# A change to a kernel

A Trainium2 kernel in raw Bass. Each change is traced through the code before it is run; then its result is given, and at the end why.

## The inputs

From the reference program:

~~~python
kernel_name = 'mk_adj_resnorm_d4_adj_r2_6e0825'
~~~

The reference program's inputs, by name, type and shape:

~~~text
x: float32 [8, 1024, 64]
adj: float32 [1024, 1024]
L0_gnn_H: float32 [1024, 64]
L0_gnn_W: float32 [64, 64]
L0_gnn_W_ind: float32 [64, 64]
L0_gnn_a_node: float32 [64]
L0_gnn_a_gn: float32 [64]
L0_gnn_a_ge: float32 [64]
L0_gnn_fcW: float32 [64, 128]
L0_gnn_fcb: float32 [128]
L0_gnn_av: float32 [128]
L1_gnn_Wh: float32 [8, 64, 128]
L1_gnn_bh: float32 [8, 128]
L1_gnn_W_out: float32 [1024, 64]
L1_gnn_b_out: float32 [64]
L2_gnn_intervention_value: float32 [1, 64]
L2_gnn_W1: float32 [64, 128]
L2_gnn_b1: float32 [64]
L2_gnn_W2: float32 [64, 64]
L2_gnn_b2: float32 [64]
L3_gnn_W: float32 [64, 64]
L3_gnn_a: float32 [128]
~~~

## The kernel

This version passes the check below. Parts that the changes do not touch are left out, as marked.

~~~python
from contextlib import ExitStack
import numpy as np
import concourse.bass as bass
from concourse import mybir
F32 = mybir.dt.float32
F16 = mybir.dt.float16
BF16 = mybir.dt.bfloat16
I32 = mybir.dt.int32
ACT = mybir.ActivationFunctionType
ALU = mybir.AluOpType
AX = mybir.AxisListType
P = 128
B, N, D = 8, 1024, 64
NT = N // P
HEADS, HID = 8, 128
E = 64
HALF = 512
NEG = -1.0e30
LOWEST = -3.0e38
SPLIT = 4096.0
LN_PEAK = 10.397207708
EPS = 1e-5
FREE = 1
# ... lines 24 to 26 left out
    def sb(self, name, shape, dt=F32):
        return self.ctx.enter_context(self.nc.sbuf_tensor(self.tag + name, shape, dt))
# ... lines 29 to 38 left out
def cols(i, width=P):
    return slice(i * width, (i + 1) * width)
def apart(eng, c):
    eng.sem_inc(c["passed"], 1)
# ... lines 43 to 106 left out
def l0_prepare(nc, w, X, st):
    with ExitStack() as ctx:
# ... lines 109 to 140 left out
        S = {k: m.sem("l0_" + k) for k in (
            "projected", "slope", "lrelu", "h_copied", "masked", "nmax", "alpha_exp", "alpha_inv", "alpha", "alphaT_ps",
            "alphaT", "agg_ps", "agg", "agg_exp", "agg_relu", "he", "edge_ps", "q", "Tse", "beta_t", "beta32",
            "beta_hi", "beta", "se_ps", "c_lg", "c_max", "c_sub", "c_exp", "c_sum", "c_inv", "c_inv2", "c_ready",
            "cT_ps", "cT_hi", "batch")}
        with nc.Block() as block:
# ... lines 147 to 185 left out
                    dve.tensor_tensor(out=lg[:, :], in0=psN[:, :], in1=lg[:, :], op=ALU.max).then_inc(S["lrelu"], 1)
# ... lines 187 to 275 left out
            def _(pe):
                pe.sem_inc(S["projected"], FREE)
                ident = st["ident"]
# ... lines 279 to 344 left out
                    dve.tensor_scalar(out=st["neg"][:, t, :], in0=adj[:, t % 2, :], scalar1=0.0, scalar2=NEG,
                                      op0=ALU.is_equal, op1=ALU.mult).then_inc(deg_part, 1)
# ... lines 347 to 395 left out
        S = {k: m.sem("edge_" + k) for k in ("beta", "coef", "v", "exp", "relu", "elu", "y", "summed", "g")}
# ... lines 397 to 512 left out
        S = {k: m.sem("comb_" + k) for k in ("staged", "tr", "indT", "fc", "tanh", "diff", "w", "w1", "gN", "d", "d2", "d3", "x")}
# ... lines 514 to 518 left out
                    pool.tensor_copy(indb[:, :, :], IND[:, :, b, :]).then_inc(S["staged"], 1)
                    pool.tensor_copy(gb[:, :], gT[:, b, :]).then_inc(S["staged"], 1)
# ... lines 521 to 593 left out
BIAS, SCALE_P, SCALE_N, WOUT = HID, HID + 1, HID + 2, HID + 3
def l1_prepare(nc, w, c, X, st):
    with ExitStack() as ctx:
# ... lines 597 to 604 left out
        S = {k: m.sem("l1p_" + k) for k in ("x_hi", "x_lo", "m_ps", "m_abs", "m_max", "pow2", "inv", "scale", "ms",
                                            "m_hi", "m_lo", "mask", "xt_ps", "xt_act", "xt_dve")}
        XP, M12, tab = st["XP"], st["M12"], st["tab"]
        with nc.Block() as block:
# ... lines 609 to 616 left out
            def _(dve):
# ... lines 618 to 622 left out
                dve.scalar_tensor_tensor(out=xp[:, :, D:2 * D], in0=x, scalar=SPLIT, in1=xp[:, :, 0:D],
                                         op0=ALU.mult, op1=ALU.subtract).then_inc(S["x_lo"], 1)
                dve.wait_ge(S["m_abs"], 1)
                dve.tensor_reduce(out=top[:, 0, :], in_=Ms[:, :, :], axis=AX.X, op=ALU.max).then_inc(S["m_abs"], 1)
# ... lines 627 to 633 left out
                dve.reciprocal(top[:, 3, :], top[:, 2, :]).then_inc(S["inv"], 1)
                dve.wait_ge(loaded, 16 * 6)
                dve.tensor_copy(tab[:, :, BIAS], bh[:, :]).then_inc(S["scale"], 1)
                dve.tensor_scalar(out=tab[:, :, SCALE_P], in0=top[:, 2, :], scalar1=2.0 ** -20, scalar2=None,
                                  op0=ALU.mult).then_inc(S["scale"], 1)
                dve.tensor_scalar(out=tab[:, :, SCALE_N], in0=top[:, 2, :], scalar1=-(2.0 ** -20), scalar2=None,
                                  op0=ALU.mult).then_inc(S["scale"], 1)
# ... lines 641 to 657 left out
            def _(pool):
                pool.memset(st["H2"][:, :, :, :], 0.0).then_inc(S["mask"], 1)
# ... lines 660 to 678 left out
            def _(act):
                act.wait_ge(S["m_ps"], 1)
                act.activation(Ms[:, :, :], psM[:, :, :], ACT.Abs).then_inc(S["m_abs"], 1)
                for b in range(B):
                    act.wait_ge(S["xt_ps"], b + 1)
                    act.activation(st["XT1"][D:P, b, :], psX[b % 2][0:D, :], ACT.Copy).then_inc(S["xt_act"], 1)
                    act.activation(st["XT1"][0:D, b, :], psX[b % 2][0:D, :], ACT.Copy).then_inc(S["xt_act"], 1)
def l1_heads(nc, c, st):
    U = B * HEADS
    with ExitStack() as ctx:
        m = Mem(nc, ctx)
        XT1, XT2, XP, M12, H2, tab, ident = (st[k] for k in ("XT1", "XT2", "XP", "M12", "H2", "tab", "ident"))
        neg = c["neg"]
        TQ = [m.sb(f"TQ{q}", [P, TAB]) for q in range(2)]
        GT = [m.sb(f"GT{q}", [P, N], F16) for q in range(2)]
        gg = m.sb("gg", [P, NT, P], F16)
        Z = m.sb("Z1", [P, 4, N])
        mx = m.sb("mx1", [P, 4])
        nb = m.sb("nb1", [P, 4])
        rs = [m.sb(f"rs{q}", [P, NT]) for q in range(2)]
        rinv = m.sb("rinv", [P, 4])
# ... lines 700 to 705 left out
        psS = [m.ps(f"psS{i}", [P, N]) for i in range(2)]
        psE = [m.ps(f"psE{i}", [P, HALF]) for i in range(2)]
# ... lines 708 to 710 left out
        S = {k: m.sem("l1_" + k) for k in (
            "table", "g_ps", "g_hi", "g_lo", "gt_ps", "gt", "scores", "masked", "bias", "exps", "transposed", "hi", "lo",
            "o_ps", "rinv", "r_ps", "r_copied", "o_scaled", "y_ps", "y_biased", "y", "h2_ps", "h2")}
        def bh(u):
            return (u // HEADS, u % HEADS)
        with nc.Block() as block:
            @block.gpsimd
            def _(pool):
                def stage(u, q):
                    pool.tensor_copy(TQ[q][:, :], tab[:, u % HEADS, :]).then_inc(S["table"], 1)
                def unit(u, q, first=False, last=False):
                    if not first:
                        pool.wait_ge(S["h2_ps"], 2 * u)
                    if not last:
                        stage(u + 1, 1 - q)
# ... lines 726 to 731 left out
            def _(pe):
# ... lines 733 to 743 left out
                def scores(u, q, t):
                    b, _ = bh(u)
                    for xt, first in ((XT1, True), (XT2, False)):
                        for hf in range(2):
                            last = pe.matmul(psS[t % 2][:, cols(hf, HALF)], GT[q][:, cols(t)], xt[:, b, cols(hf, HALF)],
                                             start=first, stop=not first)
                    last.then_inc(S["scores"], 1)
                def transpose(u, t, first=False):
                    g = NT * u + t
                    pe.wait_ge(S["exps"], g + 1)
                    for k in range(2):
                        if not (first and t == 0):
                            pe.wait_ge(S["lo"], 2 * g - 1 + k)
                        for j in range(4):
                            last = pe.transpose(psE[k][:, cols(j)], Z[:, t % 4, cols(4 * k + j)], ident[:, :])
                        last.then_inc(S["transposed"], 1)
                def attend(u, half, j0):
                    b, _ = bh(u)
                    for j in range(j0, j0 + 4):
                        pe.matmul(psA[:, :], XP[:, j, b, :], EH[half][:, j, :], start=(j == 0), stop=False)
                        last = pe.matmul(psA[:, :], XP[:, j, b, :], EL[half][:, j, :], start=False, stop=(j == NT - 1))
                    if j0:
                        last.then_inc(S["o_ps"], 1)
                def spread_sums(i):
                    pe.wait_ge(S["rinv"], i + 1)
                    for t in range(4):
                        last = pe.matmul(psB[:, cols(t)], rinv[:, t:t + 1].broadcast_to([P, P]), ident[:, :],
# ... lines 771 to 776 left out
                    pe.wait_ge(S["y"], i + 1)
                    for t in range(4):
                        last = pe.matmul(psB[:, cols(t, D)], yr[:, cols(t)], TQ[q][:, WOUT:WOUT + D],
                                         start=True, stop=True)
                    last.then_inc(S["h2_ps"], 1)
                def unit(u, q, first=False, last=False):
                    for t in range(NT):
                        if t < NT - 2:
                            pe.wait_ge(S["masked"], NT * u + t + 1)
                            scores(u, q, t + 2)
                        elif not last:
                            if t == NT - 2:
                                pe.wait_ge(S["gt"], u + 2)
                            pe.wait_ge(S["masked"], NT * u + t + 1)
# ... lines 791 to 799 stand in the diff
                                pe.wait_ge(S["h2"], 2 * u - 1)
                            if not last:
                                g_product(u + 1)
                        if t == 2 and not first:
                            if not last:
                                pe.wait_ge(S["g_lo"], u + 2)
                            else:
                                pe.wait_ge(S["h2"], 2 * u - 1)
                            spread_sums(2 * u - 1)
                        if t == 3:
                            if not first:
                                times_w(2 * u - 1, 1 - q)
                                pe.wait_ge(S["r_copied"], 2 * u)
                            if not last:
                                g_transpose(u + 1)
                        if t == 4 and not first:
                            if not last:
                                pe.wait_ge(S["gt"], u + 2)
                            times_wout(2 * u - 1, 1 - q)
                        if t == 5:
                            if not first:
                                pe.wait_ge(S["y_biased"], 2 * u)
                            pe.wait_ge(S["lo"], 16 * u + 8)
                            attend(u, 0, 0)
                        if t == 6:
                            attend(u, 0, 4)
                            if not first:
                                pe.wait_ge(S["h2"], 2 * u)
                            else:
                                pe.wait_ge(S["gt"], u + 2)
# ... lines 830 to 836 stand in the diff
                scores(0, 0, 0)
                scores(0, 0, 1)
                unit(0, 0, first=True)
                with pe.Fori(0, U // 2 - 1) as i:
                    unit(2 * i + 1, 1)
                    unit(2 * i + 2, 0)
                unit(U - 1, 1, last=True)
                times_wout(2 * U - 2, 1)
                pe.wait_ge(S["lo"], 16 * U)
                attend(U - 1, 1, 0)
                attend(U - 1, 1, 4)
                pe.wait_ge(S["h2"], 2 * U - 1)
                spread_sums(2 * U - 1)
# ... lines 850 to 852 left out
            def _(act):
                def exps(u, q, t):
                    act.wait_ge(S["bias"], NT * u + t + 1)
                    act.activation(Z[:, t % 4, :], Z[:, t % 4, :], ACT.Exp, bias=nb[:, t % 4:t % 4 + 1],
                                   scale=TQ[q][:, SCALE_P:SCALE_P + 1], accum_out=rs[q][:, t:t + 1])\
                        .then_inc(S["exps"], 1)
                def high(u, t, first=False):
                    g = NT * u + t
                    half = t // 4
                    if t % 4 == 0 and not first:
                        act.wait_ge(S["o_ps"], 2 * u + half - 1)
                    for k in range(2):
                        act.wait_ge(S["transposed"], 2 * g + k + 1)
                        act.activation(EH[half][:, 4 * k:4 * k + 4, cols(t % 4)],
                                       psE[k][:, :].rearrange("p (j n) -> p j n", n=P), ACT.Copy).then_inc(S["hi"], 1)
                def g_high(u):
                    act.wait_ge(S["g_ps"], u + 1)
                    act.activation(gg[:, :, 0:D], psB[:, :].rearrange("p (t f) -> p t f", f=D), ACT.Copy,
                                   scale=1.0 / SPLIT).then_inc(S["g_hi"], 1)
                def g_copy(u, q):
                    act.wait_ge(S["gt_ps"], u + 1)
                    act.activation(GT[q][:, :], psB16, ACT.Copy).then_inc(S["gt"], 1)
                def copy_sums(i):
                    act.wait_ge(S["r_ps"], i + 1)
                    act.activation(Rs[:, :], psB[:, :], ACT.Copy, scale=1.0 / SPLIT).then_inc(S["r_copied"], 1)
                def add_bias(i, q):
                    act.wait_ge(S["y_ps"], i + 1)
                    act.activation(yb[:, :], psA[:, :], ACT.Identity, bias=TQ[q][:, BIAS:BIAS + 1])\
                        .then_inc(S["y_biased"], 1)
                def unit(u, q, first=False, last=False):
                    for t in range(NT):
                        if t < NT - 1:
                            exps(u, q, t + 1)
                        elif not last:
                            exps(u + 1, 1 - q, 0)
                        high(u, t, first)
                        if t == 1 and not last:
                            g_high(u + 1)
                        if t == 2 and not first:
                            copy_sums(2 * u - 1)
                        if t == 3:
                            if not first:
                                add_bias(2 * u - 1, 1 - q)
                            if not last:
                                g_copy(u + 1, 1 - q)
                        if t == 6:
                            copy_sums(2 * u)
                        if t == 7:
                            add_bias(2 * u, q)
# ... lines 902 to 912 left out
            def _(dve):
                def mask(u, q, t):
                    g = NT * u + t
                    dve.wait_ge(S["scores"], g + 1)
                    apart(dve, c)
                    dve.tensor_tensor_reduce(out=Z[:, t % 4, :], in0=psS[t % 2][:, :], in1=neg[:, t, :], scale=1.0,
                                             scalar=LOWEST, op0=ALU.add, op1=ALU.max,
                                             accum_out=mx[:, t % 4:t % 4 + 1]).then_inc(S["masked"], 1)
                    if t == 0:
                        dve.wait_ge(S["table"], u + 1)
                    dve.wait_ge(S["masked"], g + 1)
                    dve.tensor_scalar(out=nb[:, t % 4:t % 4 + 1], in0=mx[:, t % 4:t % 4 + 1],
                                      scalar1=TQ[q][:, SCALE_N:SCALE_N + 1], scalar2=LN_PEAK,
                                      op0=ALU.mult, op1=ALU.add).then_inc(S["bias"], 1)
                def low(u, t):
                    g = NT * u + t
                    half = t // 4
                    for k in range(2):
                        dve.wait_ge(S["hi"], 2 * g + k + 1)
                        dve.tensor_tensor(out=EL[half][:, 4 * k:4 * k + 4, cols(t % 4)],
                                          in0=psE[k][:, :].rearrange("p (j n) -> p j n", n=P),
                                          in1=EH[half][:, 4 * k:4 * k + 4, cols(t % 4)],
                                          op=ALU.subtract).then_inc(S["lo"], 1)
# ... lines 936 to 940 left out
                def invert(i, q, half):
                    dve.wait_ge(S["exps"], 4 * i + 4)
                    dve.reciprocal(rinv[:, :], rs[q][:, 4 * half:4 * half + 4]).then_inc(S["rinv"], 1)
                def scale(i):
                    dve.wait_ge(S["r_copied"], i + 1)
                    dve.wait_ge(S["o_ps"], i + 1)
                    dve.tensor_tensor(out=OT[:, :], in0=psA[:, :], in1=Rs[:, :], op=ALU.mult).then_inc(S["o_scaled"], 1)
                def lrelu(i):
                    dve.wait_ge(S["y_biased"], i + 1)
                    dve.scalar_tensor_tensor(out=yr[:, :], in0=yb[:, :], scalar=0.01, in1=yb[:, :],
                                             op0=ALU.mult, op1=ALU.max).then_inc(S["y"], 1)
                def add_h2(i, u, half):
                    b = u // HEADS
                    dst = H2[:, 4 * half:4 * half + 4, b, :]
                    dve.wait_ge(S["h2_ps"], i + 1)
                    dve.tensor_tensor(out=dst, in0=dst, in1=psB[:, 0:4 * D].rearrange("p (t f) -> p t f", f=D),
                                      op=ALU.add).then_inc(S["h2"], 1)
                def unit(u, q, first=False, last=False):
                    for t in range(NT):
                        if t < NT - 2:
                            mask(u, q, t + 2)
                        elif not last:
                            mask(u + 1, 1 - q, t - NT + 2)
                        low(u, t)
                        if t == 0 and not first:
                            add_h2(2 * u - 2, u - 1, 0)
                            invert(2 * u - 1, 1 - q, 1)
                        if t == 1 and not last:
                            g_low(u + 1)
                        if t == 2 and not first:
                            scale(2 * u - 1)
                        if t == 3 and not first:
                            lrelu(2 * u - 1)
                        if t == 4 and not first:
                            add_h2(2 * u - 1, u - 1, 1)
                        if t == 5:
                            invert(2 * u, q, 0)
                        if t == 6:
                            scale(2 * u)
                        if t == 7:
                            lrelu(2 * u)
                g_low(0)
                mask(0, 0, 0)
                mask(0, 0, 1)
                unit(0, 0, first=True)
                with dve.Fori(0, U // 2 - 1) as i:
                    unit(2 * i + 1, 1)
                    unit(2 * i + 2, 0)
                unit(U - 1, 1, last=True)
                add_h2(2 * U - 2, U - 1, 0)
                invert(2 * U - 1, 1, 1)
                scale(2 * U - 1)
                lrelu(2 * U - 1)
# ... lines 994 to 1200 stand in the diff
        H2 = m.sb("H2", [P, NT, B, D])
        bout = m.sb("bout", [P, D])
        with ExitStack() as inner:
            mi = Mem(nc, inner)
            st = dict(c, H2=H2, XT1=mi.sb("XT1", [P, B, N], F16), XT2=mi.sb("XT2", [P, B, N], F16),
                      XP=mi.sb("XP", [P, NT, B, 2 * D], F16), M12=mi.sb("M12", [P, HEADS, D], F16),
                      tab=mi.sb("tab", [P, HEADS, TAB]))
            l1_prepare(nc, w, c, X, st)
            l1_heads(nc, c, st)
        load(nc, [(bout[:, :], w["bout"].partition_broadcast(P))], "bout")
        attention(nc, c, X, "dot", H2, {"bout": bout})
def layer2(nc, w, c, X):
    STEPS, PAIRS = 3, B // 2
    with ExitStack() as ctx:
# ... lines 1215 to 1223 left out
        psE, psH, psT, psN = (m.ps(k, [P, N]) for k in ("psE2", "psH2", "psT2", "psN2"))
        zeroed, copied, loaded = m.sem("l2_zeroed"), m.sem("l2_copied"), m.sem("l2_loaded")
        adj_loaded = m.sem("l2_adj_loaded")
        S = {k: m.sem("l2_" + k) for k in ("vt0_ps", "vt0", "eff_ps", "eff", "h_ps", "h", "v_ps", "vt", "v")}
        with nc.Block() as block:
# ... lines 1229 to 1233 left out
            def _(sp):
# ... lines 1235 to 1238 left out
                for k in range(2):
                    blk = slice(k * D, k * D + D)
                    for dst, src in ((W1a[blk, blk], w["W1T"][0:D, :]), (W1b[blk, blk], w["W1T"][D:2 * D, :]),
                                     (W2[blk, blk], w["W2T"]), (b1[blk, :], w["b1"]), (b2[blk, :], w["b2"]),
                                     (b2r[:, k, :], w["b2row"].partition_broadcast(P))):
                        sp.dma_start(dst, src).then_inc(loaded, 16)
# ... lines 1245 to 1250 left out
            def _(dve):
                dve.sem_inc(S["v"], FREE)
                dve.tensor_copy(V[:, :, :, :], X[:, :, :, :]).then_inc(copied, 1)
                dve.wait_ge(loaded, 16 * 20)
                for p in range(PAIRS):
                    dve.wait_ge(S["vt0_ps"], p + 1)
                    dve.tensor_copy(VT[:, p, :], (psE, psH, psT, psN)[p][:, :]).then_inc(S["vt0"], 1)
                with dve.Fori(0, STEPS) as s:
                    for p in range(PAIRS):
                        i = PAIRS * s + p
                        dve.wait_ge(S["v_ps"], i + 1 + FREE)
                        dve.tensor_scalar(out=VT[:, p, :], in0=psT[:, :], scalar1=b2[:, 0:1], scalar2=None, op0=ALU.add)\
                            .then_inc(S["vt"], 1)
                        dve.tensor_tensor(out=V[:, :, 2 * p:2 * p + 2, :].rearrange("p t b f -> p t (b f)"),
                                          in0=psN[:, :].rearrange("p (t c) -> p t c", c=P),
                                          in1=b2r[:, :, :].rearrange("p b f -> p (b f)").unsqueeze(1)
                                          .broadcast_to([P, NT, P]), op=ALU.add).then_inc(S["v"], 1)
                dve.wait_ge(S["v"], STEPS * PAIRS + FREE)
                dve.tensor_tensor(out=X[:, :, :, :].rearrange("p t b f -> p (t b f)"),
                                  in0=X[:, :, :, :].rearrange("p t b f -> p (t b f)"),
                                  in1=V[:, :, :, :].rearrange("p t b f -> p (t b f)"), op=ALU.add).then_inc(copied, 1)
            @block.tensor
            def _(pe):
                pe.sem_inc(S["v_ps"], FREE)
# ... lines 1275 to 1298 left out
                def output(s, p):
# ... lines 1300 to 1306 left out
                    last.then_inc(S["v_ps"], 1)
# ... lines 1308 to 1316 left out
            def _(act):
                act.sem_inc(S["eff"], FREE)
                with act.Fori(0, STEPS) as s:
                    for p in range(PAIRS):
                        i = PAIRS * s + p
                        act.wait_ge(S["eff_ps"], i + 1)
                        act.activation(EF[:, :], psE[:, :], ACT.Copy).then_inc(S["eff"], 1)
                        act.wait_ge(S["h_ps"], i + 1)
                        act.wait_ge(S["v_ps"], i + FREE)
                        act.activation(HT[:, :], psH[:, :], ACT.Relu, bias=b1[:, 0:1]).then_inc(S["h"], 1)
def layer3(nc, w, c, X):
    with ExitStack() as ctx:
        m = Mem(nc, ctx)
        W3T, W3 = m.sb("W3T", [D, D]), m.sb("W3", [D, D])
        a3 = m.sb("a3", [D, 2])
        a3b = m.sb("a3b", [D, 2, P])
        A = [m.sb(f"A{k}", [D, P]) for k in range(2)]
        with ExitStack() as inner:
# ... lines 1335 to 1337 left out
            with nc.Block() as block:
                @block.sync
                def _(sp):
                    for dst, src in ((W3T[:, :], w["W3T"]), (W3[:, :], w["W3"]), (a3[:, :], w["a3"])):
                        sp.dma_start(dst, src).then_inc(loaded, 16)
                @block.vector
                def _(dve):
# ... lines 1345 to 1347 left out
                    for k in range(2):
                        dve.tensor_scalar(out=a3b[:, k, :], in0=a3b[:, k, :], scalar1=a3[:, k:k + 1], scalar2=None,
                                          op0=ALU.mult).then_inc(rep, 1)
                    dve.wait_ge(a_ps, 1)
                    for k in range(2):
                        dve.tensor_copy(A[k][:, :], psA[:, k, :]).then_inc(done, 1)
# ... lines 1354 to 1361 left out
def build(nc, w, out, layers=(0, 1, 2, 3)):
    with ExitStack() as ctx:
        m = Mem(nc, ctx)
        X = m.sb("X", [P, NT, B, D])
        c = {"ident": m.sb("ident", [P, P]), "ident16": m.sb("ident16", [P, P], F16),
             "built": m.sem("ident_built"), "passed": m.sem("passed"),
             "neg": m.sb("neg", [P, NT, N], BF16)}
# ... lines 1369 to 1377 left out
        with nc.Block() as block:
            @block.sync
            def _(sp):
                sp.dma_start(out, X[:, :, :, :]).then_inc(stored, 16)
# ... lines 1382 to 1419 left out
~~~

## The check

Each version is built for the chip and then run in the instruction-level simulator with its race detector on. The run must end, and the outputs must be finite and agree with the reference within bounds. A version can fail by a data race, a semaphore race, a deadlock, NaN or inf, wrong values, a read of memory that it has not written, or a refusal by the build. The simulator fills memory that was never written with NaN and refuses most reads of bytes that still belong to an earlier tile.

## Change 1, to the kernel above

~~~diff
--- before.py
+++ after.py
@@ -791,9 +791,10 @@
                             scores(u + 1, 1 - q, t - NT + 2)
                         transpose(u, t, first)
                         if t == 0 and not first:
+                            pe.wait_ge(S["lo"], 16 * u)
+                            pe.wait_ge(S["y_biased"], 2 * u - 1)
+                            attend(u - 1, 1, 0)
                             times_wout(2 * u - 2, 1 - q)
-                            pe.wait_ge(S["lo"], 16 * u)
-                            attend(u - 1, 1, 0)
                         if t == 1:
                             if not first:
                                 attend(u - 1, 1, 4)
@@ -830,7 +831,6 @@
                             spread_sums(2 * u)
                         if t == 7:
                             times_w(2 * u, q)
-                            pe.wait_ge(S["y_biased"], 2 * u + 1)
                 g_product(0)
                 g_transpose(0)
                 pe.wait_ge(S["gt"], 1)
@@ -994,207 +994,296 @@
                 add_h2(2 * U - 1, U - 1, 1)
 def attention(nc, c, X, kind, src, wts):
     dot = kind == "dot"
+    AHEAD = 2 if dot else 3
     with ExitStack() as ctx:
         m = Mem(nc, ctx, kind + "_")
         neg, ident = c["neg"], c["ident"]
-        Xb = m.sb("Xb", [P, NT, D])
-        Tb = m.sb("Tb", [D, N])
-        Hb = m.sb("Hb", [P, NT, D])
+        Xb = [m.sb(f"Xb{q}", [P, NT, D]) for q in range(2)]
+        Tb = [m.sb(f"Tb{q}", [D, N]) for q in range(2)]
+        Hb = Xb if dot else [m.sb(f"Hb{q}", [P, NT, D]) for q in range(2)]
         Z = m.sb("Z2", [P, 4, N])
-        L = None if dot else m.sb("L2s", [P, 2, N])
+        Z1 = None if dot else m.sb("Z1s", [P, 2, N])
+        Z2 = None if dot else m.sb("Z2s", [P, 2, N])
         mx = m.sb("mx2", [P, 4])
         na = m.sb("na2", [P, 4])
-        nb = m.sb("nb2", [P, 4])
-        rs = m.sb("rs2", [P, 2, NT])
-        e1 = m.sb("e1", [P, 2, NT])
+        nm = m.sb("nm2", [P, 4])
+        nb = m.sb("nb2", [P, 4, 2])
+        rs = [m.sb(f"rs2{q}", [P, NT]) for q in range(2)]
+        ri = m.sb("ri2", [P, NT])
+        e1 = [m.sb(f"e1{q}", [P, NT, 2]) for q in range(2)]
         ET = m.sb("ET", [P, 2, NT, P])
         o = m.sb("o2", [P, NT, D])
+        oe = m.sb("o2e", [P, NT, D])
         o2 = m.sb("o2b", [P, NT, D])
         psS = [m.ps(f"psT{i}", [P, N]) for i in range(2)]
         psE = [m.ps(f"psU{i}", [P, HALF]) for i in range(2)]
         psO = m.ps("psO", [P, NT, D])
         psV = m.ps("psV", [P, HALF])
         S = {k: m.sem("at_" + k) for k in (
-            "staged", "t_ps", "t", "v_ps", "v", "e1", "scores", "masked", "na", "slope", "lrelu", "bias", "exps",
-            "transposed", "ev0", "ev1", "o_ps", "rinv", "o1", "o2", "oexp", "o3", "x")}
+            "staged", "t_ps", "t", "v_ps", "v", "e1_ps", "e1", "e2_ps", "scores", "masked", "na", "nm", "bias", "exps",
+            "joined", "transposed", "ev0", "ev1", "o_ps", "rinv", "o1", "o2", "oexp", "o3", "x")}
+        weights_ready = S["exps"] if dot else S["joined"]
+        def phases(eng, unit):
+            unit(0, 0, first=True)
+            with eng.Fori(0, B // 2 - 1) as i:
+                unit(2 * i + 1, 1)
+                unit(2 * i + 2, 0)
+            unit(B - 1, 1, last=True)
         with nc.Block() as block:
             @block.gpsimd
             def _(pool):
-                with pool.Fori(0, B) as b:
-                    pool.wait_ge(S["o_ps"], NT * b + FREE)
-                    pool.tensor_copy(Xb[:, :, :], src[:, :, b, :]).then_inc(S["staged"], 1)
+                def stage(b, q):
+                    pool.tensor_copy(Xb[q][:, :, :], src[:, :, b, :]).then_inc(S["staged"], 1)
+                def add_x(b):
+                    pool.wait_ge(S["o3"], b + 1)
+                    pool.tensor_tensor(out=X[:, :, b, :], in0=X[:, :, b, :], in1=o2[:, :, :], op=ALU.add)\
+                        .then_inc(S["x"], 1)
+                def unit(b, q, first=False, last=False):
+                    if not first:
+                        pool.wait_ge(S["o_ps"], NT * b)
+                    if not last:
+                        stage(b + 1, 1 - q)
+                    if not first:
+                        add_x(b - 1)
+                pool.sem_inc(S["x"], FREE)
+                stage(0, 0)
+                phases(pool, unit)
+                add_x(B - 1)
             @block.tensor
             def _(pe):
-                pe.sem_inc(S["o_ps"], FREE)
-                with pe.Fori(0, B) as b:
-                    pe.wait_ge(S["staged"], b + 1)
-                    pe.wait_ge(S["masked"], NT * b + FREE)
-                    apart(pe, c)
-                    for t in range(NT):
-                        last = pe.transpose(psS[0][0:D, cols(t)], Xb[:, t, :], ident[:, :])
+                def prepare_x(b, q, half, first=False):
+                    if half == 0:
+                        pe.wait_ge(S["staged"], b + 1)
+                    if not first or half:
+                        if half == 0 and not dot:
+                            pe.wait_ge(S["e1"], 2 * b)
+                        else:
+                            pe.wait_ge(S["t"], 2 * b + half)
+                        apart(pe, c)
+                    for t in range(4):
+                        last = pe.transpose(psV[0:D, cols(t)], Xb[q][:, 4 * half + t, :], ident[:, :])
                     last.then_inc(S["t_ps"], 1)
-                    pe.wait_ge(S["t"], b + 1)
-                    if not dot:
-                        pe.wait_ge(S["v"], b + FREE)
-                        for t in range(NT):
-                            last = pe.matmul(psV[:, cols(t, D)], Tb[:, cols(t)], wts["W3T"][:, :], start=True, stop=True)
-                        last.then_inc(S["v_ps"], 1)
-                        for t in range(NT):
-                            last = pe.matmul(psS[1][:, t:t + 1], Tb[:, cols(t)], wts["A"][0][:, 0:1], start=True, stop=True)
-                        last.then_inc(S["scores"], 1)
-                        for hf in range(2):
-                            last = pe.matmul(psS[0][:, cols(hf, HALF)], wts["A"][1][:, :], Tb[:, cols(hf, HALF)],
-                                             start=True, stop=True)
-                        last.then_inc(S["scores"], 1)
-                    def scores(t):
-                        for hf in range(2):
-                            last = pe.matmul(psS[t % 2][:, cols(hf, HALF)], Tb[:, cols(t)], Tb[:, cols(hf, HALF)],
-                                             start=True, stop=True)
-                        last.then_inc(S["scores"], 1)
-                    def attend(t):
+                def prepare_v(b, q):
+                    pe.wait_ge(S["t"], 2 * b + 2)
+                    for t in range(NT):
+                        last = pe.matmul(psV[:, cols(t, D)], Tb[q][:, cols(t)], wts["W3T"][:, :], start=True, stop=True)
+                    last.then_inc(S["v_ps"], 1)
+                def prepare_e(b, q, early=False):
+                    pe.wait_ge(S["v"], b + 1)
+                    for t in range(NT):
+                        last = pe.matmul(psV[:, t:t + 1], Tb[q][:, cols(t)], wts["A"][0][:, 0:1], start=True, stop=True)
+                    last.then_inc(S["e1_ps"], 1)
+                    if not early:
+                        pe.wait_ge(S["masked"], NT * (b - 1))
+                    for hf in range(2):
+                        last = pe.matmul(psS[q][:, cols(hf, HALF)], wts["A"][1][:, :], Tb[q][:, cols(hf, HALF)],
+                                         start=True, stop=True)
+                    last.then_inc(S["e2_ps"], 1)
+                def scores(q, t):
+                    for hf in range(2):
+                        last = pe.matmul(psS[t % 2][:, cols(hf, HALF)], Tb[q][:, cols(t)], Tb[q][:, cols(hf, HALF)],
+                                         start=True, stop=True)
+                    last.then_inc(S["scores"], 1)
+                def attend(b, q, t, early=False):
+                    g = NT * b + t
+                    pe.wait_ge(S["ev0"], g + 1)
+                    pe.wait_ge(S["ev1"], g + 1)
+                    if t == 0 and not early:
+                        pe.wait_ge(S["o1"], b)
+                    for j in range(NT):
+                        last = pe.matmul(psO[:, t, :], ET[:, t % 2, j, :], Hb[q][:, j, :],
+                                         start=(j == 0), stop=(j == NT - 1))
+                    last.then_inc(S["o_ps"], 1)
+                def unit(b, q, first=False, last=False):
+                    for t in range(NT):
                         g = NT * b + t
-                        pe.wait_ge(S["ev0"], g + 1 + FREE)
-                        pe.wait_ge(S["ev1"], g + 1 + FREE)
-                        if t == 0:
-                            pe.wait_ge(S["o1"], b + FREE)
-                            pe.wait_ge(S["v"], b + 1 + FREE)
-                        for j in range(NT):
-                            last = pe.matmul(psO[:, t, :], ET[:, t % 2, j, :], Hb[:, j, :],
-                                             start=(j == 0), stop=(j == NT - 1))
-                        last.then_inc(S["o_ps"], 1)
-                    if dot:
-                        scores(0)
-                        scores(1)
-                    for t in range(NT):
-                        g = NT * b + t
-                        if dot and t + 2 < NT:
-                            pe.wait_ge(S["masked"], g + 1 + FREE)
-                            scores(t + 2)
-                        pe.wait_ge(S["exps"], g + 1)
+                        if dot:
+                            if t + 2 < NT:
+                                pe.wait_ge(S["masked"], g + 1)
+                                scores(q, t + 2)
+                            elif not last:
+                                if t + 2 == NT:
+                                    pe.wait_ge(S["t"], 2 * b + 4)
+                                pe.wait_ge(S["masked"], g + 1)
+                                scores(1 - q, t + 2 - NT)
+                        if t == 0 and not first:
+                            attend(b - 1, 1 - q, NT - 1)
+                        pe.wait_ge(weights_ready, g + 1)
                         for k in range(2):
-                            pe.wait_ge(S[f"ev{k}"], g + FREE)
+                            if not (first and t == 0):
+                                pe.wait_ge(S[f"ev{k}"], g)
                             for j in range(4):
-                                last = pe.transpose(psE[k][:, cols(j)], Z[:, t % 4, cols(4 * k + j)], ident[:, :])
-                            last.then_inc(S["transposed"], 1)
+                                end = pe.transpose(psE[k][:, cols(j)], Z[:, t % 4, cols(4 * k + j)], ident[:, :])
+                            end.then_inc(S["transposed"], 1)
                         if t:
-                            attend(t - 1)
-                    attend(NT - 1)
+                            attend(b, q, t - 1, first)
+                        if not last:
+                            if t in (1, 2):
+                                prepare_x(b + 1, 1 - q, t - 1)
+                            if t == 3 and not dot:
+                                prepare_v(b + 1, 1 - q)
+                            if t == 4 and not dot:
+                                prepare_e(b + 1, 1 - q, first)
+                prepare_x(0, 0, 0, True)
+                prepare_x(0, 0, 1, True)
+                if dot:
+                    pe.wait_ge(S["t"], 2)
+                    scores(0, 0)
+                    scores(0, 1)
+                else:
+                    prepare_v(0, 0)
+                    prepare_e(0, 0, True)
+                phases(pe, unit)
+                attend(B - 1, 1, NT - 1)
             @block.scalar
             def _(act):
-                act.sem_inc(S["v"], FREE)
-                act.sem_inc(S["ev0"], FREE)
-                with act.Fori(0, B) as b:
-                    act.wait_ge(S["t_ps"], b + 1)
-                    act.activation(Tb[:, :], psS[0][0:D, :], ACT.Copy).then_inc(S["t"], 1)
+                def copy_t(b, q, half):
+                    act.wait_ge(S["t_ps"], 2 * b + half + 1)
+                    act.activation(Tb[q][:, cols(half, HALF)], psV[0:D, :], ACT.Copy).then_inc(S["t"], 1)
+                def copy_v(b, q):
+                    act.wait_ge(S["v_ps"], b + 1)
+                    act.activation(Hb[q][:, :, :], psV[:, :].rearrange("p (t f) -> p t f", f=D), ACT.Copy)\
+                        .then_inc(S["v"], 1)
+                def exps(b, q, t):
+                    g = NT * b + t
+                    r = t % 4
+                    act.wait_ge(S["bias"], g + 1)
                     if dot:
-                        act.wait_ge(S["o_ps"], NT * b + FREE)
-                        act.activation(Hb[:, :, :], Xb[:, :, :], ACT.Copy).then_inc(S["v"], 1)
-                    else:
-                        act.wait_ge(S["v_ps"], b + 1)
-                        act.wait_ge(S["o_ps"], NT * b + FREE)
-                        act.activation(Hb[:, :, :], psV[:, :].rearrange("p (t f) -> p t f", f=D), ACT.Copy)\
-                            .then_inc(S["v"], 1)
-                    def exps(t):
+                        act.activation(Z[:, r, :], Z[:, r, :], ACT.Exp, bias=nb[:, r, 0:1],
+                                       accum_out=rs[q][:, t:t + 1]).then_inc(S["exps"], 1)
+                        return
+                    act.activation(Z1[:, t % 2, :], Z[:, r, :], ACT.Exp, bias=nb[:, r, 0:1])
+                    act.activation(Z2[:, t % 2, :], Z[:, r, :], ACT.Exp, bias=nb[:, r, 1:2], scale=0.2)\
+                        .then_inc(S["exps"], 1)
+                def exp_o(b):
+                    act.wait_ge(S["o1"], b + 1)
+                    act.activation(oe[:, :, :], o[:, :, :], ACT.Exp).then_inc(S["oexp"], 1)
+                def unit(b, q, first=False, last=False):
+                    for t in range(NT):
                         g = NT * b + t
-                        if not dot:
-                            if t == 0:
-                                act.wait_ge(S["e1"], 2 * b + 2)
-                            act.wait_ge(S["masked"], g + 1 + FREE)
-                            act.activation(L[:, t % 2, :], Z[:, t % 4, :], ACT.Identity, scale=0.2,
-                                           bias=e1[:, 1, t:t + 1]).then_inc(S["slope"], 1)
-                            act.wait_ge(S["lrelu"], g + 1)
-                        act.wait_ge(S["bias"], g + 1)
-                        act.activation(Z[:, t % 4, :], Z[:, t % 4, :], ACT.Exp, bias=nb[:, t % 4:t % 4 + 1],
-                                       accum_out=rs[:, 0, t:t + 1]).then_inc(S["exps"], 1)
-                    exps(0)
-                    for t in range(NT):
-                        g = NT * b + t
-                        if t + 1 < NT:
-                            exps(t + 1)
+                        ahead = t + AHEAD - 1
+                        if ahead < NT:
+                            exps(b, q, ahead)
+                        elif not last:
+                            exps(b + 1, 1 - q, ahead - NT)
                         act.wait_ge(S["transposed"], 2 * g + 1)
-                        if t >= 2:
-                            act.wait_ge(S["o_ps"], g - 1 + FREE)
+                        if not (first and t < 2):
+                            act.wait_ge(S["o_ps"], g - 1)
                         act.activation(ET[:, t % 2, 0:4, :], psE[0][:, :].rearrange("p (j n) -> p j n", n=P), ACT.Copy)\
                             .then_inc(S["ev0"], 1)
-                    if not dot:
-                        act.wait_ge(S["o1"], b + 1 + FREE)
-                        act.activation(o2[:, :, :], o[:, :, :], ACT.Exp).then_inc(S["oexp"], 1)
+                        if t in (1, 2) and not last:
+                            copy_t(b + 1, 1 - q, t - 1)
+                        if t == 3 and not last and not dot:
+                            copy_v(b + 1, 1 - q)
+                        if t == 1 and not first and not dot:
+                            exp_o(b - 1)
+                copy_t(0, 0, 0)
+                copy_t(0, 0, 1)
+                if not dot:
+                    copy_v(0, 0)
+                for t in range(AHEAD - 1):
+                    exps(0, 0, t)
+                phases(act, unit)
+                if not dot:
+                    exp_o(B - 1)
             @block.vector
             def _(dve):
-                dve.sem_inc(S["masked"], FREE)
-                dve.sem_inc(S["o1"], FREE)
-                dve.sem_inc(S["ev1"], FREE)
-                with dve.Fori(0, B) as b:
-                    if not dot:
-                        dve.wait_ge(S["scores"], 2 * b + 2)
-                        dve.tensor_copy(e1[:, 0, :], psS[1][:, 0:NT]).then_inc(S["e1"], 1)
-                        dve.tensor_scalar(out=e1[:, 1, :], in0=psS[1][:, 0:NT], scalar1=0.2, scalar2=None, op0=ALU.mult)\
-                            .then_inc(S["e1"], 1)
+                def copy_e1(b, q):
+                    dve.wait_ge(S["e1_ps"], b + 1)
+                    dve.tensor_copy(e1[q][:, :, 0], psV[:, 0:NT]).then_inc(S["e1"], 1)
+                    dve.tensor_scalar(out=e1[q][:, :, 1], in0=psV[:, 0:NT], scalar1=0.2, scalar2=None, op0=ALU.mult)\
+                        .then_inc(S["e1"], 1)
+                def mask(b, q, t):
+                    g = NT * b + t
+                    r = slice(t % 4, t % 4 + 1)
+                    if dot:
+                        dve.wait_ge(S["scores"], g + 1)
+                    elif t == 0:
+                        dve.wait_ge(S["e2_ps"], b + 1)
+                    apart(dve, c)
+                    dve.tensor_tensor_reduce(out=Z[:, t % 4, :], in0=psS[t % 2 if dot else q][:, :],
+                                             in1=neg[:, t, :], scale=1.0, scalar=LOWEST, op0=ALU.add, op1=ALU.max,
+                                             accum_out=mx[:, r]).then_inc(S["masked"], 1)
+                    dve.wait_ge(S["masked"], g + 1)
+                    if dot:
+                        dve.tensor_scalar(out=nb[:, t % 4, 0:1], in0=mx[:, r], scalar1=-1.0, scalar2=None, op0=ALU.mult)\
+                            .then_inc(S["bias"], 1)
+                        return
+                    if t == 0:
                         dve.wait_ge(S["e1"], 2 * b + 2)
-                    def mask(t):
+                    dve.tensor_scalar(out=na[:, r], in0=mx[:, r], scalar1=e1[q][:, t, 0:1], scalar2=-1.0,
+                                      op0=ALU.add, op1=ALU.mult).then_inc(S["na"], 1)
+                    dve.wait_ge(S["na"], g + 1)
+                    dve.scalar_tensor_tensor(out=nm[:, r], in0=na[:, r], scalar=0.2, in1=na[:, r],
+                                             op0=ALU.mult, op1=ALU.min).then_inc(S["nm"], 1)
+                    dve.wait_ge(S["nm"], g + 1)
+                    dve.tensor_scalar(out=nb[:, t % 4, :], in0=e1[q][:, t, :], scalar1=nm[:, r], scalar2=None,
+                                      op0=ALU.add).then_inc(S["bias"], 1)
+                def join(b, q, t):
+                    g = NT * b + t
+                    dve.wait_ge(S["exps"], g + 1)
+                    dve.scalar_tensor_tensor(out=Z[:, t % 4, :], in0=Z1[:, t % 2, :], scalar=1.0, in1=Z2[:, t % 2, :],
+                                             op0=ALU.mult, op1=ALU.max,
+                                             accum_out=rs[q][:, t:t + 1]).then_inc(S["joined"], 1)
+                def normalise(b, q):
+                    dve.wait_ge(weights_ready, NT * b + NT)
+                    dve.reciprocal(ri[:, :], rs[q][:, :]).then_inc(S["rinv"], 1)
+                    dve.wait_ge(S["rinv"], b + 1)
+                    dve.wait_ge(S["o_ps"], NT * b + NT)
+                    dve.tensor_tensor(out=o[:, :, :], in0=psO[:, :, :],
+                                      in1=ri[:, :].unsqueeze(2).broadcast_to([P, NT, D]), op=ALU.mult)\
+                        .then_inc(S["o1"], 1)
+                def finish(b):
+                    if dot:
+                        dve.wait_ge(S["o1"], b + 1)
+                        dve.tensor_tensor(out=oe[:, :, :], in0=o[:, :, :],
+                                          in1=wts["bout"][:, :].unsqueeze(1).broadcast_to([P, NT, D]), op=ALU.add)\
+                            .then_inc(S["o2"], 1)
+                    else:
+                        dve.wait_ge(S["oexp"], b + 1)
+                        dve.tensor_scalar(out=oe[:, :, :], in0=oe[:, :, :], scalar1=1.0, scalar2=-1.0, op0=ALU.min,
+                                          op1=ALU.add).then_inc(S["o2"], 1)
+                    dve.wait_ge(S["o2"], b + 1)
+                    dve.wait_ge(S["x"], b + FREE)
+                    apart(dve, c)
+                    if dot:
+                        dve.scalar_tensor_tensor(out=o2[:, :, :], in0=oe[:, :, :], scalar=0.01, in1=oe[:, :, :],
+                                                 op0=ALU.mult, op1=ALU.max).then_inc(S["o3"], 1)
+                    else:
+                        dve.scalar_tensor_tensor(out=o2[:, :, :], in0=o[:, :, :], scalar=0.0, in1=oe[:, :, :],
+                                                 op0=ALU.max, op1=ALU.add).then_inc(S["o3"], 1)
+                def unit(b, q, first=False, last=False):
+                    for t in range(NT):
                         g = NT * b + t
-                        r = slice(t % 4, t % 4 + 1)
-                        if dot:
-                            dve.wait_ge(S["scores"], g + 1)
-                        apart(dve, c)
-                        dve.tensor_tensor_reduce(out=Z[:, t % 4, :], in0=psS[t % 2 if dot else 0][:, :],
-                                                 in1=neg[:, t, :], scale=1.0, scalar=LOWEST, op0=ALU.add, op1=ALU.max,
-                                                 accum_out=mx[:, r]).then_inc(S["masked"], 1)
-                        dve.wait_ge(S["masked"], g + 1 + FREE)
-                        if dot:
-                            dve.tensor_scalar(out=nb[:, r], in0=mx[:, r], scalar1=-1.0, scalar2=None, op0=ALU.mult)\
-                                .then_inc(S["bias"], 1)
-                            return
-                        dve.tensor_scalar(out=na[:, r], in0=mx[:, r], scalar1=e1[:, 0, t:t + 1], scalar2=-1.0,
-                                          op0=ALU.add, op1=ALU.mult).then_inc(S["na"], 1)
-                        dve.wait_ge(S["na"], g + 1)
-                        dve.scalar_tensor_tensor(out=nb[:, r], in0=na[:, r], scalar=0.2, in1=na[:, r],
-                                                 op0=ALU.mult, op1=ALU.min).then_inc(S["bias"], 1)
-                    def lrelu(t):
-                        g = NT * b + t
-                        dve.wait_ge(S["slope"], g + 1)
-                        dve.scalar_tensor_tensor(out=Z[:, t % 4, :], in0=Z[:, t % 4, :], scalar=e1[:, 0, t:t + 1],
-                                                 in1=L[:, t % 2, :], op0=ALU.add, op1=ALU.max).then_inc(S["lrelu"], 1)
-                    mask(0)
-                    mask(1)
-                    if not dot:
-                        lrelu(0)
-                    for t in range(NT):
-                        g = NT * b + t
-                        if t + 2 < NT:
-                            mask(t + 2)
-                        if not dot and t + 1 < NT:
-                            lrelu(t + 1)
+                        if t + AHEAD < NT:
+                            mask(b, q, t + AHEAD)
+                        elif not last:
+                            mask(b + 1, 1 - q, t + AHEAD - NT)
+                        if not dot:
+                            if t + 1 < NT:
+                                join(b, q, t + 1)
+                            elif not last:
+                                join(b + 1, 1 - q, 0)
+                        if t == 0 and not first:
+                            normalise(b - 1, 1 - q)
                         dve.wait_ge(S["transposed"], 2 * g + 2)
-                        if t >= 2:
-                            dve.wait_ge(S["o_ps"], g - 1 + FREE)
+                        if not (first and t < 2):
+                            dve.wait_ge(S["o_ps"], g - 1)
                         dve.tensor_copy(ET[:, t % 2, 4:8, :], psE[1][:, :].rearrange("p (j n) -> p j n", n=P))\
                             .then_inc(S["ev1"], 1)
-                    dve.wait_ge(S["exps"], NT * b + NT)
-                    dve.reciprocal(rs[:, 1, :], rs[:, 0, :]).then_inc(S["rinv"], 1)
-                    dve.wait_ge(S["rinv"], b + 1)
-                    dve.wait_ge(S["o_ps"], NT * b + NT + FREE)
-                    dve.tensor_tensor(out=o[:, :, :], in0=psO[:, :, :],
-                                      in1=rs[:, 1, :].unsqueeze(2).broadcast_to([P, NT, D]), op=ALU.mult)\
-                        .then_inc(S["o1"], 1)
-                    dve.wait_ge(S["o1"], b + 1 + FREE)
-                    if dot:
-                        dve.tensor_tensor(out=o[:, :, :], in0=o[:, :, :],
-                                          in1=wts["bout"][:, :].unsqueeze(1).broadcast_to([P, NT, D]), op=ALU.add)\
-                            .then_inc(S["o2"], 1)
-                        dve.wait_ge(S["o2"], b + 1)
-                        dve.scalar_tensor_tensor(out=o2[:, :, :], in0=o[:, :, :], scalar=0.01, in1=o[:, :, :],
-                                                 op0=ALU.mult, op1=ALU.max).then_inc(S["o3"], 1)
-                    else:
-                        dve.wait_ge(S["oexp"], b + 1)
-                        dve.tensor_scalar(out=o[:, :, :], in0=o[:, :, :], scalar1=0.0, scalar2=None, op0=ALU.max)\
-                            .then_inc(S["o2"], 1)
-                        dve.wait_ge(S["o2"], b + 1)
-                        dve.scalar_tensor_tensor(out=o2[:, :, :], in0=o2[:, :, :], scalar=-1.0, in1=o[:, :, :],
-                                                 op0=ALU.add, op1=ALU.min).then_inc(S["o3"], 1)
-                    dve.wait_ge(S["o3"], b + 1)
-                    dve.tensor_tensor(out=X[:, :, b, :], in0=X[:, :, b, :], in1=o2[:, :, :], op=ALU.add)\
-                        .then_inc(S["x"], 1)
+                        if t == 4 and not last and not dot:
+                            copy_e1(b + 1, 1 - q)
+                        if t == 2 and not first:
+                            finish(b - 1)
+                if not dot:
+                    copy_e1(0, 0)
+                for t in range(AHEAD):
+                    mask(0, 0, t)
+                if not dot:
+                    join(0, 0, 0)
+                phases(dve, unit)
+                normalise(B - 1, 1)
+                finish(B - 1)
 def layer1(nc, w, c, X):
     with ExitStack() as ctx:
         m = Mem(nc, ctx)
~~~

### Trace

1. Hunks in order.
 - `l1_heads`, `unit`, `t == 0`: `attend(u - 1, 1, 0)` goes ahead of `times_wout(2 * u - 2, 1 - q)`, with a new `pe.wait_ge(S["y_biased"], 2 * u - 1)`. It touches psA, psB, `lo`, `y_biased`.
 - `t == 7`: the wait `y_biased >= 2u+1` goes.
 - `attention`: Xb, Tb, Hb, rs, e1 are doubled; L is replaced by `Z1` and `Z2`, each `[P, 2, N]`; `nb` becomes `[P, 4, 2]`; nm, ri, oe are new; semaphores e1_ps, e2_ps, nm, joined are new, slope and lrelu go.
 - Pool stages and adds into X. PE, ACT and DVE are pipelined across batches, with AHEAD 2 (dot) or 3.

2. Is psA still protected? times_w(2u-2) fills psA at t = 7 of unit u-1, and `add_bias` reads it and increments `y_biased` to 2u-1. The next psA writer is attend(u-1,1,0), now behind exactly that count. The scores and transposes in between go to psS and psE. For the tail after unit(U-1), `times_wout(2U-2, 1)` needs y >= 2U-1, as its left-out first lines may not show; the printed twin in the middle reads `pe.wait_ge(S["y"], i + 1)`. `lrelu` increments y only after `y_biased >= i+1`, so the tail attend is ordered too.

3. Can the swap at t = 0 deadlock? attend needs lo 16u, produced by low(u-1,7), which DVE issues before it reaches add_h2(2u-2). That add waits for h2_ps 2u-1, which comes after attend. No circle forms. psB is untouched by attend, and `h2 >= 2u-1` still precedes g_product.

4. Space. PSUM holds psS 2 x 4 KiB, psE 2 x 2 KiB, psO 2 KiB, psV 2 KiB: 16 KiB, eight banks, as before. In SBUF the growth is about 22 KiB per partition for the non-dot kind (Xb 2, Tb 4, Hb 2, Z1 and Z2 16 less L 8, oe 2, small ones). X, neg and the attention buffers together are near 100 KiB, so room remains.

5. psV chain, non-dot. prepare_x half 0 waits e1 >= 2b, half 1 waits t >= 2b+1, prepare_v waits t >= 2b+2, prepare_e waits v >= b+1. Each reader is finished before the next write. psS[1-q] for b+1 = 1 is fresh (early), for b+1 = 2 it waits masked >= 8, which is all of batch 0. These banks are ordered.

6. psO and o. attend(b,0) waits o1 >= b; normalise(b) waits o_ps >= 8b+8, met by attend(b,7) at PE unit b+1, t = 0. exp_o(b) reads o, and finish(b) waits oexp >= b+1 before normalise(b+1) rewrites it. The o2 buffer: finish(b) waits x >= b+1, with FREE and b adds. Ordered.

7. Staging. stage(b+1) rewrites Xb[1-q] after o_ps >= 8b, so attends and transposes of b-1 are done. In the non-dot kind src is X, but stage reads slice b+1 while add_x writes slice b-1. Each partition stays with its own Q7 core. No conflict.

8. Z slots, non-dot. mask(t+3) writes slot (t-1)%4; DVE iteration t-1 already waited `transposed >= 2(g-1)+2`. join(t-1) came before on the same queue and had waited for ACT's read. Slot reuse holds.

9. Arithmetic. nm = min(0.2 na, na) = -lrelu(M); the two biases are e1 + nm and 0.2 e1 + nm; max(exp a, exp b) = exp(max(a,b)). Both exponents are at most about 0. The elu form max(o,0) + min(exp o, 1) - 1 is right. Whether `accum_out` of `scalar_tensor_tensor` with op1 max sums the outputs is a builder matter that the Trainium skill does not say.

10. Z1 and Z2 have two slots but ACT runs two tiles ahead. What holds exps(t+2) back until join(t) has read slot t%2? First trips:
 - DVE prologue: copy_e1(0), mask 0, mask 1, mask 2, then `join(0, 0, 0)`.
 - ACT prologue: copies, `for t in range(AHEAD - 1)` gives exps 0 (slot 0) and exps 1 (slot 1). Then unit 0, t = 0: ahead = 0+3-1 = 2, so exps(0,0,2) writes `Z1[:, 0, :]` and `Z2[:, 0, :]`.
 - exps(2) waits only `act.wait_ge(S["bias"], g + 1)`, bias >= 3. bias 3 is the last instruction of mask(2), issued just before join(0).
 - join(0) waits exps >= 1 and reads `Z1[:, t % 2, :]`, slot 0. It increments `joined`, on which ACT never waits.
 So when bias reaches 3, ACT may start exps(2) into slot 0 while join(0) reads slot 0.

11. Does an indirect edge close it? Before exps(2), ACT has waited for t_ps, v_ps and bias 1, 2, 3. None follows join(0). The first `transposed` wait, which follows joined 1 through PE, stands after exps(2) in the iteration. Middle trip, b = 3, t = 3, g = 27: exps(3,5) writes slot 1, which join(3,3) reads. ACT has waited bias 30 (mask(3,5), issued in DVE iteration t = 2 before join(3,3)) and in its own iteration t = 2 `transposed >= 53`, which needs joined 27, that is join(3,2). joined 28 is needed. copy_t(b+1) in iteration 2 rides on PE work after tile 2 only. The gap remains there.

12. Last batch, t = 5, g = 61: exps(7,7) in slot 1 against join(7,5). ACT has waited transposed 121, joined 61, whereas join(7,5) is joined 62. Same gap. Separate engines run in parallel unless a semaphore stands between them, as the Trainium skill's architecture page says; queue order helps nothing here.

13. Dot kind: it exponentiates Z in place, four slots, and never touches Z1, so layer 1 has no such fault. Deadlock for both kinds: join(t+1) needs exps(t+1), issued by ACT an iteration earlier; PE at t needs joined 8b+t+1, given at DVE t-1; copy_e1(b+1) at t = 4 comes after the ev1 copy PE needs. The queues advance.

14. Weighing. The one certain fault is the unordered pair in layer 3: ACT's write of Z1/Z2 slot t%2 for tile t+2 against DVE's `join` read of tile t. It exists from the first batch on. The bias increment is immediately followed by the join, so the overlap is also likely in time. Refusal of `accum_out` is only a possibility. The forecast is a data race.

Verdict before the run: it fails with a data race (chance of passing: 5 in 100).

### Result

The version failed with a data race.

~~~text
RaceCondition: Single-core race (core 0)
WRITE(add_Z1s) without proper synchronization with prior op READ(add_Z1s) which is DVE instruction #4570, but this WRITE is only synchronized with DVE instructions through #4569.
Prior Instruction I-7368 : DVE TensorScalarPtr wait:S[add_at_exps]>=1 out=[dt.float32@add_Z2_set:[[4096, 128], [1, 1024]], dt.float32@add_rs20_set:[[8, 128], [1, 1]]] in=[dt.float32@add_Z1s_set:[[2048, 128], [1, 1024]], 1, dt.float32@add_Z2s_set:[[2048, 128], [1, 1024]]] op0=AluOpType.mult reverse0=False op1=AluOpType.max reverse1=False apply_transpose=False is_tensor_scalar_addr=False is_scalar_tensor_tensor=True is_tensor_tensor_scan=False negate_second_output=False  update:S[add_at_joined]++1
Current Instruction I-6988 : ACT Activation wait:S[add_at_bias]>=3 out=[dt.float32@add_Z1s_set:[[2048, 128], [1, 1024]]] in=[dt.float32@add_Z2_set+2048:[[4096, 128], [1, 1024]], dt.float32@add_nb2_set+4:[[8, 128], [1, 1]], 1, 0] func=ActivationFunctionType.Exp 
~~~

## Trying a fix

Step 10 found it: the message's WRITE is `exps(0, 0, 2)` behind `add_at_bias` >= 3 (DVE #4569), the READ is `join(0, 0, 0)`, DVE #4570. ACT must wait `joined` >= g - 1 before refilling either slot; one wait ahead of `Z1` covers `Z2`.

~~~diff
--- before.py
+++ after.py
@@ -1145,5 +1145,5 @@
                     act.activation(Hb[q][:, :, :], psV[:, :].rearrange("p (t f) -> p t f", f=D), ACT.Copy)\
                         .then_inc(S["v"], 1)
-                def exps(b, q, t):
+                def exps(b, q, t, early=False):
                     g = NT * b + t
                     r = t % 4
@@ -1153,4 +1153,6 @@
                                        accum_out=rs[q][:, t:t + 1]).then_inc(S["exps"], 1)
                         return
+                    if not early:
+                        act.wait_ge(S["joined"], g - 1)
                     act.activation(Z1[:, t % 2, :], Z[:, r, :], ACT.Exp, bias=nb[:, r, 0:1])
                     act.activation(Z2[:, t % 2, :], Z[:, r, :], ACT.Exp, bias=nb[:, r, 1:2], scale=0.2)\
@@ -1183,5 +1185,5 @@
                     copy_v(0, 0)
                 for t in range(AHEAD - 1):
-                    exps(0, 0, t)
+                    exps(0, 0, t, True)
                 phases(act, unit)
                 if not dot:
~~~

Tile g - 2 last used the slot, and its join brings `joined` to g - 1, so both writes follow that read. The join stands directly after the mask already awaited and needs only an older exponential, so no circle forms. The two prologue tiles find fresh slots and skip the wait. What remains is whether `accum_out` beside `ALU.max` sums as intended, which the race may have hidden. Chance of passing: 83 in 100.

The patched version passed the check.

The run bears out the cause: with ACT waiting on `joined`, the check passes. The wait cures the race and orders no more than slot reuse needs; it gives up only the overlap of an exponential with the join of the tile two before it, which was the fault. The pass answers the forecast's doubt about `accum_out` in the simulator; the patched version was not run on a chip. The printed lines show no second place to mend.

## Why change 1 failed

Engines run in parallel and only a semaphore orders them, as the Trainium skill's overview says. A producer that refills a slot therefore needs a count raised by the slot's reader, or by something ordered after that read. In the old code ACT's wait on `lrelu` gave it that for the two slots of `L`; the change dropped it. A chip would be exposed too: the join could take a later tile's exponentials.

The trace in hindsight. Step 10 decided it; steps 11 and 12 correctly found the same gap in later trips (28 and 62 needed, 27 and 61 held). Step 4 is false: "the growth is about 22 KiB" should be about 18 KiB, since 2 + 4 + 2 + 8 + 2 = 18 plus small buffers; the conclusion on space stands. Step 2 calls the printed `pe.wait_ge(S["y"], i + 1)` a twin's; the lines after it multiply by `WOUT` and raise `h2_ps`, so it is the wait of `times_wout` itself, and the conclusion on the tail stands. That `src` is X in the non-dot kind, in step 7, rests on left-out lines. The patched version settles for the simulator the doubts on space, deadlock and the other orderings, and on the `accum_out` of the join in step 9.

To carry over. When a pipeline is deepened, compare each buffer's slot count with the producer's lead, and find the wait by which the producer learns that the consumer has read the slot it reuses; a wait on an instruction queued just before that read does not cover it.
